# A change to a kernel

A Trainium2 kernel in raw Bass. Each change is traced through the code before it is run; then its result is given, and at the end why.

## The inputs

From the reference program:

~~~python
kernel_name = 'mk_adaln_d2_jaxref_r8_11a483'
~~~

The reference program's inputs, by name, type and shape:

~~~text
L0_attn_inputs: float32 [8, 1024, 128]
L0_attn_Wq: float32 [128, 32]
L0_attn_Wk: float32 [128, 32]
L0_attn_Wvdown: float32 [128, 32]
L0_attn_Wvup: float32 [32, 128]
L0_ffn_Wg: float32 [128, 128]
L0_ffn_bg: float32 [128]
L0_ffn_We: float32 [8, 128, 128]
L0_ffn_be: float32 [8, 128]
L0_c: float32 [8, 128]
L0_wmod: float32 [128, 768]
L1_attn_Wq: float32 [128, 128]
L1_attn_Wk: float32 [128, 128]
L1_attn_Wv: float32 [128, 128]
L1_attn_Wout: float32 [128, 128]
L1_attn_bout: float32 [128]
L1_ffn_W1: float32 [8, 512, 128]
L1_ffn_b1: float32 [8, 512]
L1_ffn_W2: float32 [8, 128, 512]
L1_ffn_b2: float32 [8, 128]
L1_c: float32 [8, 128]
L1_wmod: float32 [128, 768]
~~~

## The kernel

This version passes the check below. Parts that the changes do not touch are left out, as marked.

~~~python
import numpy as np
import concourse.bass as bass
import concourse.mybir as mybir
F32 = mybir.dt.float32
BF16 = mybir.dt.bfloat16
U32 = mybir.dt.uint32
ALU = mybir.AluOpType
ACT = mybir.ActivationFunctionType
AX = mybir.AxisListType
P = 128
B, N, C = 8, 1024, 128
T = N // P
D0 = 32
EXPERTS = 8
HEADS, DH = 16, 8
INTER = 512
KC = INTER // P
BANK = 512
HALVES = N // BANK
QUARTER = BANK // 2
KEPT, LAG, LAG_MOST = 6, 2, 5
# ... lines 22 to 36 left out
VW = DH + 1
COLUMN_TILE = 32
LEAD = 16
PAIRS = B * HEADS // 2
PERIOD = T * HEADS // 2
UNITS = 2 * T
# ... lines 43 to 66 left out
def half_line(half):
    first = 4 * half
# ... lines 69 to 72 left out
    for t in range(first, first + 4):
        out += [(3, ("moe_a", t))] if t > first else []
        out += [(1, ("moe", t))] + ([(1, ("hm", t + 2))] if t < first + 2 else [])
    out += [(1, ("residual", half)), (2, ("stats", 2, half, 0)), (1, ("stats", 2, half, 1)), (1, ("apply", 2, half)), (3, ("channels", 2, half))]
    for w in range(2):
        out += [(2 - w, ("qk1", w, half)), (0, ("parts", w, half))]
    return out + [(1, ("v1", half))]
WEIGHTS_LINE = [(0, ("load_w12",)), (5, ("wout",)), (0, ("w2T",)), (2, ("wff_a",)), (1, ("wff",)), (1, ("x_bias",))]
BACK_LINE = [(0, ("sums_load",)), (6, ("sums",)), (2, ("sums_out",)), (3, ("sums_in",)), (5, ("numerators", 0)), (1, ("numerators", 1)),
# ... lines 82 to 91 stand in the diff
FRONT_FROM, WEIGHTS_FROM, BACK_FROM, LOAD_BEFORE = -200, 90, 132, 11
SWITCH, LIGHT = 0.9, 5.1
def quarters(*stage):
    return [(*stage, half, part) for half in range(2) for part in range(2)]
def lay_out():
    at, filled, busy = {}, set(), {"dve": set(), "act": set()}
# ... lines 98 to 100 left out
        for gap, stage in line:
# ... lines 102 to 116 left out
    for pair in range(HEADS // 2):
# ... lines 118 to 121 left out
    for half in range(HALVES):
# ... lines 123 to 125 left out
ALONE = """
# ... lines 127 to 143 left out
def make_plan():
    first = [(name, *map(int, at)) for name, *at in (words.split() for words in ALONE.split(","))]
    plan, ahead = {}, []
    for (name, n, *more), at in lay_out().items():
        pairs = name in [stage[0] for gap, stage in NM_LINE]
        for b in range(B):
            h, stage = at + 2 * b * PERIOD, (name, b * HEADS // 2 + n if pairs else b, *more)
            if stage in first:
                continue
            if h < -2 * LEAD:
                ahead.append((h, stage))
# ... lines 155 to 161 stand in the diff
        return (len(terms(at[1])) + 3) // 4, True
    if name == "v0":
        return 2, True
    if name == "scores":
        return chunks(at[1])[at[2]][1] / P, True
    if name in ("channels", "channels_b", "transpose_p", "w2T"):
# ... lines 168 to 171 left out
def value_table(plan):
    total = PAIRS * UNITS
    best = {0: (0.0, ())}
    states = []
    for h in range(total + LAG):
        some = [side_work(s) for s in plan.get(h, ())]
        inside, outside = sum(w for w, tiled in some if tiled), sum(w for w, tiled in some if not tiled)
        new = {}
        for left, (cost, at) in best.items():
# ... lines 181 to 187 stand in the diff
                load = inside + outside + 2 * count + SWITCH * ((count > 0 or inside > 0) + (outside > 0))
                sums = cost + max(load, LIGHT) ** 2
                if now not in new or sums < new[now][0]:
                    new[now] = (sums, left, count)
        states.append(new)
        best = {now: (entry[0], ()) for now, entry in new.items()}
    table, now = {}, 0
    for h in range(total + LAG - 1, -1, -1):
        _, left, count = states[h][now]
        table[h], now = count, left
    done = 0
# ... lines 199 to 204 left out
        self.bank, self.filled, self.by, self.emptied, self.before = bank, filled, by, emptied, before
def side_table(first, plan, last):
    table, held, counts, filled = {}, {}, {"act": 0, "dve": 0}, 0
    steps = [s for at in sorted(plan) for s in plan[at]]
    for stages, banks in ((first, 2 * BUFFERS + 1), (steps, 1), (last, 2 * BUFFERS + 1)):
# ... lines 210 to 229 left out
class Engine:
    def __init__(self, e, own):
        self.e, self.own, self.count, self.waited = e, own, 0, {}
    def wait_ge(self, sem, value):
        if value > self.waited.get(sem.name, 0):
            self.waited[sem.name] = value
            self.e.wait_ge(sem, value)
    def tally(self, instruction):
        instruction.then_inc(self.own, 1)
        self.count += 1
        return self.count
SEMAPHORES = """pe_own act_own dve_own pool_own
in_c in_qk in_first in_rest in_x0 in_x1 in_x2 in_x3 be3_in
c_exp c_silu c_transposed cT mod_mm0 mod_mm1 mod gate_mm gate w0_transposed wqkT a0_mm a0 w_transposed wT1 b1T
half_ready two_ones zero_rows low_zero v1_ones pv_zero be_split operands_set ident_bf
side_filled side_act side_dve
up_weights sums0_0 sums0_1 over_sums0_0 over_sums0_1 stats0 stats1 small0 small1 xn0 xn1 stats_attn0 stats_attn1 small_attn0 small_attn1 xn_attn0 xn_attn1 split0_0 split0_1 split1_0 split1_1 later masked nm0 p0 top0 top1 ngmx0 ngmx1 index0 index1 onehot0 onehot1
# ... lines 247 to 253 stand in the diff
    first, plan, last = make_plan()
    values_at = value_table(plan)
    copied_at = {h: units[-1] // UNITS for h, units in values_at.items() if units and units[-1] % UNITS == UNITS - 1}
    side, before_steps = side_table(first, plan, last)
    unit_order, unit_at = unit_table()
    def sb(name, shape, dt=F32):
        return ctx.enter_context(nc.sbuf_tensor(name, shape, dt))
    pv_psum = ctx.enter_context(nc.psum_tensor("pv_psum", [P, BANK], F32))
# ... lines 262 to 265 left out
    ident, tril, iota8 = const_sb[:, 0:P], const_sb[:, P:2 * P], const_sb[:, 2 * P:]
# ... lines 267 to 279 left out
    xs = [sb(f"x{i}", [P, T, C]) for i in range(4)]
# ... lines 281 to 302 left out
    hm = [sb(f"hm{i}", [C, EXPERTS, P]) for i in range(2)]
# ... lines 304 to 306 left out
    v1 = [sb(f"v1_{i}", [P, T, HEADS, VW]) for i in range(2)]
# ... lines 308 to 311 left out
    p0T_first = [p0T[0][:, :, :], p0T[1][:, :, :], spare[:, 2 * (T + 1) * P:3 * (T + 1) * P].rearrange("p (k q) -> p k q", q=P)]
    mx = [sb(f"row_max{i}", [P, 2, T, HALVES]) for i in range(2)]
    nm, nm_r = sb("nm", [P, 2, T]), sb("nm_r", [P, 2, T])
    nm_parts = sb("nm_parts", [P, 2, PARTS, T], BF16)
# ... lines 316 to 321 stand in the diff
    hT_b = sb("hT_b", [C, N])
    st_b, mv_b, sm_b = sb("st_b", [P, T, 6]), sb("mv_b", [P, T, 2]), sb("sm_b", [P, 3, T])
    w1_sb, w2_sb = sb("w1_sb", [P, KC, C]), sb("w2_sb", [C, INTER])
    w2T = sb("w2T", [P, KC, C])
    wmod = [t[:, 0:6 * C].rearrange("p (j c) -> p j c", c=C) for t in (numer, over_sums)]
# ... lines 327 to 332 left out
    wff = sb("wff", [C, 2, C])
    woutb, boutb = sb("woutb", [C, C]), sb("boutb", [P, C])
    products_dram = nc.dram_tensor("products", [2, 2, PRODUCTS, HEADS * DH, N], BF16, kind="Internal").ap()
    masks_dram = nc.dram_tensor("masks_rows", [EXPERTS, N], BF16, kind="Internal").ap()
    attention_dram = nc.dram_tensor("attention", [2, HEADS, VW, N], F32, kind="Internal").ap()
    over_sums_dram = nc.dram_tensor("over_sums_rows", [HEADS, N], F32, kind="Internal").ap()
    def batch_row(b):
        return ident[:, b:b + 1].broadcast_to([P, P])
    def rows(tile):
# ... lines 342 to 344 left out
    def halves(half):
        return slice(4 * half, 4 * half + 4), slice(half * BANK, (half + 1) * BANK)
    def loaded(b):
        return S[f"in_x{b % 4}"], 16 * (b // 4 + 1)
    def operands(g):
# ... lines 350 to 355 stand in the diff
        at = unit_at[kind, n]
        before = unit_order[at - BUFFERS] if at >= BUFFERS else None
        return buffers[at % BUFFERS], before
    def s0_of(b, i):
# ... lines 360 to 368 left out
    def store_parts(queue, b, w, half, some=slice(None)):
        cols = halves(half)[1]
        for r0, r1, part in PART_RUNS[w][some]:
            src = qk1_parts[w][:, part:part + r1 - r0, cols] if w else qk1_parts[w][:, part:part + 1, cols].broadcast_to([P, r1 - r0, BANK])
            dst = products_dram[b % 2, w, r0:r1, :, cols].rearrange("r p n -> p r n")
            queue.dma_start(dst, src).then_inc(S[f"parts{w}"], 16)
    def fetch_operands(queue, g, w):
        b, slot, p0 = g // GROUPS, g % SLOTS, (g % GROUPS) * GROUP
        for of in range(GROUP):
            for hh in range(2):
                head = DH * (2 * (p0 + of) + hh)
                queue.dma_start((q_ops, k_ops)[w][rows_of(hh, K_MAX), slot, of, :],
                                products_dram[b % 2, w, :, head:head + DH, :]).then_inc(S[f"operands{slot}"], 16)
    def rows_of(hh, count):
        return slice(ROW_HALF * hh, ROW_HALF * hh + count)
    def tensor_program():
        e, pe = nc.tensor, Engine(nc.tensor, S["pe_own"])
        def empty(key):
            u = side[key]
            if u.before:
                pe.wait_ge(S["side_" + u.before.by], u.before.emptied)
            return psum[u.bank]
        def emptied(*key):
            u = side[key]
            pe.wait_ge(S["side_" + u.by], u.emptied)
        def tiled(out, weight, moving, start, stop):
            for q in range(0, weight.shape[-1], COLUMN_TILE):
                m = e.matmul(out[q:q + COLUMN_TILE, :], weight[:, q:q + COLUMN_TILE], moving, start=start, stop=stop)
            return m
        def four(v, weight, moving):
            for j in range(4):
                m = tiled(v[:, j * C:(j + 1) * C], weight(j), moving, True, True)
            m.then_inc(S["side_filled"], 1)
# ... lines 402 to 439 left out
            tiled(v, batch_row(b), gate_sb[:, :, :].rearrange("p j c -> p (j c)"), True, True).then_inc(S["side_filled"], 1)
# ... lines 441 to 452 left out
            tiled(v, a0[:, :], hT0[:, halves(half)[1]], True, True).then_inc(S["side_filled"], 1)
# ... lines 454 to 465 left out
            tiled(v[:, 0:w], g0[:, i * P:(i + 1) * P], hT0[:, at:at + w], True, True).then_inc(S["side_filled"], 1)
# ... lines 467 to 499 left out
        def moe_a(b, t):
# ... lines 501 to 504 left out
            pe.wait_ge(S["hm"], b * T + t + 1)
            for k in range(EXPERTS // 2):
                tiled(o, hm[t % 2][:, k, :], we[:, k, :], False, False)
        def moe(b, t):
# ... lines 509 to 512 left out
        def qk1(b, w, half):
            v = empty(("qk1", b, w, half))
            emptied("channels", b, 2, half)
            tiled(v, wT1[:, w, :], hT_f[:, halves(half)[1]], True, True).then_inc(S["side_filled"], 1)
        def v1_stage(b, half):
# ... lines 518 to 520 left out
        def nm_stage(pair):
            v = empty(("nm", pair)).bitcast(BF16)[0:PARTS * 2 * T, 0:P]
            pe.wait_ge(S["nm_split"], pair + 1)
            pe.wait_ge(S["ident_bf"], 1)
            parts = nm_parts[:, :, :, :].rearrange("p h r i -> p (h r i)")
# ... lines 526 to 529 left out
        def w2T_stage(b):
            v = empty(("w2T", b))
            pe.wait_ge(S["w12_in"], 32 * (b + 1))
# ... lines 533 to 535 left out
        def wff_a(b):
# ... lines 537 to 540 left out
        def wff_stage(b):
            v = psum[side["wff", b].bank][:, 0:2 * C]
            for j in range(KC):
                tiled(v[:, C:2 * C], b1T[:, b * KC + j:b * KC + j + 1].broadcast_to([P, P]), w2T[:, j, :], j == 0, False)
            tiled(v[:, C:2 * C], batch_row(b), b2_sb[:, :], False, True).then_inc(S["side_filled"], 1)
        def wout_mm(b, half):
# ... lines 547 to 553 stand in the diff
            transposes(v, xn_b, half)
        def ffn(b, half):
            v = empty(("ffn", b, half))
            emptied("channels_b", b, half)
            emptied("wff", b)
# ... lines 559 to 565 stand in the diff
                pe.wait_ge(S[before[0] + "_done"], before[1] + 1)
            return buffer
        def max_scores(n):
            pair, i, half = n // (2 * T), n // 2 % T, n % 2
            slot, of = pair // GROUP % SLOTS, pair % GROUP
# ... lines 571 to 585 left out
        def values(n):
            pair, kb, half = n // (2 * T), n // 2 % T, n % 2
            b, hp = divmod(pair, HEADS // 2)
            if n % (2 * T) == 0:
                pe.wait_ge(S["pv_zero"], 1)
                pe.wait_ge(S["pv_copied"], pair)
# ... lines 592 to 621 left out
    def scalar_program():
        e, act = nc.scalar, Engine(nc.scalar, S["act_own"])
        def filled(*key):
            act.wait_ge(S["side_filled"], side[key].filled)
            return psum[side[key].bank]
        def four(v):
            return v.rearrange("p (t c) -> p t c", c=C)
# ... lines 629 to 676 left out
        def times_v(b, i):
            v, rows = filled("times_v", b, i), COLUMN_TILE * min(4, len(terms(i)))
# ... lines 679 to 688 left out
        def exp0(b, i):
# ... lines 690 to 694 left out
            if i % 4 == 3:
                tiles = halves(i // 4)[0]
                act.wait_ge(S["low_zero"], 2)
                e.activation(e0[:, tiles], nm0[:, tiles], ACT.Exp, bias=neg[:, :]).then_inc(S[f"sums0_{i // 4}"], 1)
        def transpose_p(b, i, c):
# ... lines 700 to 703 left out
            e.copy(pT[:, some[0]:some[-1] + 1, :].rearrange("p k q -> p (k q)"), v[:, 0:len(some) * P]).then_inc(S["side_act"], 1)
# ... lines 705 to 711 left out
        def onehotT_stage(b, half):
            v, cols = filled("onehotT", b, half), halves(half)[1]
            if b:
                act.wait_ge(S["side_filled"], side["moe", b - 1, 4 * half + 3].filled)
                act.wait_ge(S[f"masks_out{half}"], 16 * b)
            act.wait_ge(S["zero_rows"], 2)
            e.copy(onehotT[0:PARTS * EXPERTS, cols], v.bitcast(BF16)[0:PARTS * EXPERTS, 0:BANK]).then_inc(S["side_act"], 1)
        def moe(b, t):
# ... lines 720 to 723 left out
        def qk1(b, w, half):
            v, cols = filled("qk1", b, w, half), halves(half)[1]
            act.wait_ge(S[f"parts{w}"], 16 * STORES * b)
# ... lines 727 to 731 left out
            e.copy(qk1_rest(w)[:, cols], v).then_inc(S["side_act"], 1)
        def parts(b, w, half):
# ... lines 734 to 736 left out
        def v1_stage(b, half):
            v = filled("v1", b, half)
            act.wait_ge(S["pv_done"], (b - 1) * 2 * PERIOD)
            e.copy(v1[b % 2][:, halves(half)[0], :, 0:DH], v.rearrange("p (t h d) -> p t h d", t=4, d=DH)).then_inc(S["side_act"], 1)
        def nm_stage(pair):
# ... lines 742 to 744 left out
            e.copy(nm_rows[pair % 2][:, :], v).then_inc(S["side_act"], 1)
        def w2T_stage(b):
            v = filled("w2T", b)
            if b:
                act.wait_ge(S["side_filled"], side["wff", b - 1].filled)
            e.copy(w2T[:, :, :].rearrange("p k c -> p (k c)"), v).then_inc(S["side_act"], 1)
        def channels_b(b, half):
            v = filled("channels_b", b, half)
            if b:
                act.wait_ge(S["side_filled"], side["ffn", b - 1, 1].filled)
            e.activation(hT_b[:, halves(half)[1]], v, ACT.Identity, scale=modT[:, 1, 3, b:b + 1], bias=modT[:, 1, 2, b:b + 1]).then_inc(S["side_act"], 1)
        stages = {"gates": gates_stage, "channels": channels, "g0": g0_stage, "v0": v0_stage, "times_v": times_v, "scores": scores, "exp0": exp0,
                  "transpose_p": transpose_p, "gating": gating, "onehotT": onehotT_stage, "moe": moe, "qk1": qk1, "parts": parts, "v1": v1_stage,
                  "nm": nm_stage, "w2T": w2T_stage, "channels_b": channels_b}
        def exps(n):
            if n >= KEPT:
                act.wait_ge(S["pv_done"], n - KEPT + 1)
            act.wait_ge(S["exp_filled"], n + 1)
            act.wait_ge(S["side_filled"], side["times_v", 0, T - 1].filled)
# ... lines 764 to 772 stand in the diff
            if name in stages:
                stages[name](*at)
        for h in range(-2 * LEAD, PAIRS * UNITS + 2):
            if 0 <= h < PAIRS * UNITS:
# ... lines 777 to 785 left out
    def vector_program():
        e, dve = nc.vector, Engine(nc.vector, S["dve_own"])
        def after(instruction):
            dve.wait_ge(dve.own, dve.tally(instruction))
        def filled(*key):
            dve.wait_ge(S["side_filled"], side[key].filled)
            return psum[side[key].bank]
        def four(v):
            return v.rearrange("p (t c) -> p t c", c=C)
# ... lines 795 to 797 left out
        e.memset(low[3 * COLUMN_TILE:P, 1, :], 0.0).then_inc(S["low_zero"], 1)
# ... lines 799 to 810 left out
        def norm_apply(src, xn, sm, half, small, signal):
            dve.wait_ge(*small)
            tiles = halves(half)[0]
# ... lines 814 to 816 left out
        def stats(b, which, half, part):
            if which == 0:
                dve.wait_ge(*loaded(b))
            if which == 1:
                dve.wait_ge(S["side_dve"], side["up", b, half].emptied)
# ... lines 822 to 832 left out
        for half, part in ((0, 0), (0, 1), (1, 0), (1, 1)):
# ... lines 834 to 869 left out
        def parts(b, w, half):
# ... lines 871 to 885 left out
        def up(b, half):
            o, x, tiles = four(filled("up", b, half)), xs[b % 4], halves(half)[0]
# ... lines 888 to 893 left out
        def wg_stage(b, half):
            v = filled("wg", b, half)
            dve.wait_ge(S["side_filled"], side["channels", b, 1, half].filled)
            e.tensor_tensor(xn_f[:, halves(half)[0], :], four(v), bg_rows[:, :].unsqueeze(1).broadcast_to([P, 4, C]), op=ALU.add).then_inc(S["side_dve"], 1)
        def top(b, half, part):
            dve.wait_ge(S["side_dve"], side["wg", b, half].emptied)
            for t in two(half, part):
                m = e.max(top8[:, t, :], xn_f[:, t, :])
            m.then_inc(S[f"top{half}"], 1)
        def index(b, half, part):
            dve.wait_ge(S[f"top{half}"], 2 * b + part + 1)
# ... lines 905 to 907 left out
        def onehot_stage(b, half):
            tiles = halves(half)[0]
# ... lines 910 to 914 left out
            e.tensor_tensor(onehot[:, tiles, :, :], iota8.unsqueeze(1).unsqueeze(1).broadcast_to([P, 4, PARTS, EXPERTS]),
                            eidx_f[:, tiles].unsqueeze(2).unsqueeze(3).broadcast_to([P, 4, PARTS, EXPERTS]), op=ALU.is_equal).then_inc(S[f"onehot{half}"], 1)
        def over_gating(b, half):
            tiles = halves(half)[0]
            dve.wait_ge(S[f"gexp{half}"], b + 1)
            e.reciprocal(gp[:, tiles], gsum[:, tiles]).then_inc(S[f"gp{half}"], 1)
# ... lines 921 to 930 left out
        def hm_stage(b, t):
# ... lines 932 to 935 left out
            if t >= 2:
                dve.wait_ge(S["side_filled"], side["moe", b, t - 2].filled)
            cols = slice(t * P, (t + 1) * P)
            e.tensor_tensor(hm[t % 2][:, :, :], masks[:, :, cols], hT_f[:, cols].unsqueeze(1).broadcast_to([C, EXPERTS, P]),
                            op=ALU.mult).then_inc(S["hm"], 1)
        def residual(b, q):
            if b:
                return
            tiles, x = halves(q)[0], xs[b % 4]
            dve.wait_ge(S["side_act"], side["moe", b, 4 * q + 3].emptied)
            after(e.tensor_tensor(xn_f[:, tiles, :], xn_f[:, tiles, :], gates[b % 3][:, 1, :].unsqueeze(1).broadcast_to([P, 4, C]), op=ALU.mult))
            e.tensor_tensor(x[:, tiles, :], x[:, tiles, :], xn_f[:, tiles, :], op=ALU.add).then_inc(S[f"x2_{q}"], 1)
        def maxima(pair):
            dve.wait_ge(S["max_done"], 2 * T * (pair + 1))
            dve.wait_ge(S["nm_split"], pair)
            e.tensor_reduce(nm[:, :, :], mx[pair % 2][:, :, :, :], axis=AX.X, op=ALU.max, negate=True).then_inc(S["nm"], 1)
        def wff_stage(b):
            v = filled("wff", b)
            dve.wait_ge(S["side_act"], side["gates", b].emptied)
            if b:
                dve.wait_ge(S["side_filled"], side["ffn", b - 1, 1].filled)
                dve.wait_ge(S["x_wff"], b)
            e.tensor_tensor(wff[:, :, :], v[:, 0:2 * C].rearrange("p (j c) -> p j c", c=C),
# ... lines 959 to 978 stand in the diff
                return
            dve.wait_ge(S["side_filled"], side["channels_b", b - 1, half].filled)
# ... lines 981 to 991 stand in the diff
            dve.wait_ge(S["nm"], pair - 1)
            e.tensor_reduce(mx[pair % 2][:, :, i, half], unit("max", n)[0][:, :, :], axis=AX.X, op=ALU.max).then_inc(S["max_done"], 1)
        for name, *at in first:
            if (name, *at) == GATE_AT:
# ... lines 996 to 1009 left out
    def gpsimd_program():
        e, pool = nc.gpsimd, Engine(nc.gpsimd, S["pool_own"])
        def after(instruction):
            pool.wait_ge(pool.own, pool.tally(instruction))
        def norm_small(mv, sm, half, signal):
            tiles = halves(half)[0]
            e.tensor_scalar(sm[:, 0, tiles], mv[:, tiles, 0], -1.0, 0.0, ALU.mult, ALU.add)
            after(e.tensor_scalar(sm[:, 1, tiles], mv[:, tiles, 1], 1.0, EPS, ALU.mult, ALU.add))
            e.tensor_tensor(sm[:, 2, tiles], sm[:, 1, tiles], minus_half[:, tiles], op=ALU.pow).then_inc(signal, 1)
        def norm_apply(src, xn, sm, half, small, signal):
            pool.wait_ge(*small)
            tiles = halves(half)[0]
# ... lines 1022 to 1045 left out
        def gates_stage(b):
# ... lines 1047 to 1050 left out
            e.tensor_tensor(wvub[:, :], wvu[:, :], gates[b % 3][:, 0, :], op=ALU.mult).then_inc(S["up_weights"], 1)
        def sums0(b, half):
            tiles = halves(half)[0]
# ... lines 1054 to 1059 left out
        def parts(b, w, half):
# ... lines 1061 to 1078 left out
        def scores(b, i, c):
# ... lines 1080 to 1084 left out
            if c == len(chunks(i)) - 1:
# ... lines 1086 to 1092 left out
                e.tensor_scalar(rest[:, 0:n], s[:, P:P + n], 0.0, NEG, ALU.is_equal, ALU.mult).then_inc(S["masked"], 1)
        def top(b, half, part):
            if not part:
                return
            tiles = halves(half)[0]
            pool.wait_ge(S[f"top{half}"], 2 * b + 2)
            e.tensor_scalar(ngmx[:, tiles], top8[:, tiles, 0], -1.0, 0.0, ALU.mult, ALU.add).then_inc(S[f"ngmx{half}"], 1)
        def hm_stage(b, t):
# ... lines 1101 to 1105 left out
            pool.wait_ge(S["side_filled"], side["moe", *before].filled)
            cols = slice(t * P, (t + 1) * P)
            e.tensor_tensor(hm[t % 2][:, :, :], masks[:, :, cols], hT_f[:, cols].unsqueeze(1).broadcast_to([C, EXPERTS, P]),
                            op=ALU.mult).then_inc(S["hm"], 1)
        def residual(b, q):
            if b == 0:
                return
            tiles, x = halves(q)[0], xs[b % 4]
            pool.wait_ge(S["side_act"], side["moe", b, 4 * q + 3].emptied)
            after(e.tensor_tensor(xn_f[:, tiles, :], xn_f[:, tiles, :], gates[b % 3][:, 1, :].unsqueeze(1).broadcast_to([P, 4, C]), op=ALU.mult))
            e.tensor_tensor(x[:, tiles, :], x[:, tiles, :], xn_f[:, tiles, :], op=ALU.add).then_inc(S[f"x2_{q}"], 1)
        def nm_split(pair):
            pool.wait_ge(S["nm"], pair + 1)
            if pair:
                pool.wait_ge(S["side_filled"], side["nm", pair - 1].filled)
# ... lines 1121 to 1123 left out
            e.tensor_tensor(nm_parts[:, :, 2, :], nm_r[:, :, :], nm_parts[:, :, 1, :], op=ALU.subtract).then_inc(S["nm_split"], 1)
        def wout_stage(b):
# ... lines 1126 to 1128 left out
            if b:
                pool.wait_ge(S["side_filled"], side["wout_mm", b - 1, 1].filled)
            e.tensor_tensor(woutb[:, :], wT1[:, 3, :], gate[:, 2, :], op=ALU.mult)
            e.tensor_tensor(boutb[:, :], bout_rows[:, :], gate[:, 2, :], op=ALU.mult).then_inc(S["wout"], 1)
        def x_bias(b):
            x = xs[b % 4]
            pool.wait_ge(S["wout"], b + 1)
            for half in range(HALVES):
                pool.wait_ge(*norm("xn", b, 2, half))
            e.tensor_tensor(x[:, :, :], x[:, :, :], rows(boutb[:, :]), op=ALU.add).then_inc(S["x_bias"], 1)
        def numerators(b, half):
            if b == B - 1:
                return
            pool.wait_ge(S["numer_in"], 16 * (b + 1))
# ... lines 1143 to 1148 stand in the diff
            pool.wait_ge(S["stats_b"], 2 * b + half + 1)
            norm_small(mv_b, sm_b, half, S["small_b"])
        def apply_b(b, half):
            if b == B - 1:
                return
            pool.wait_ge(S["a0"], 1)
            if b:
                pool.wait_ge(S["side_filled"], side["channels_b", b - 1, half].filled)
            norm_apply(xs[b % 4], xn_b, sm_b, half, (S["small_b"], 2 * b + half + 1), S["xn_b"])
        def x_wff(b):
            x = xs[b % 4]
            pool.wait_ge(S["side_dve"], side["wff", b].emptied)
# ... lines 1161 to 1167 stand in the diff
        for name, *at in first:
            if name in stages and (name, *at) not in quarters("stats", 0, 0):
                stages[name](*at)
        for h in range(-2 * LEAD, PAIRS * UNITS + 2):
            for name, *at in plan.get(h, ()):
                if name in stages:
# ... lines 1174 to 1177 left out
    def sync_program():
        e, sp = nc.sync, Engine(nc.sync, None)
        def load_x(b):
            if b >= 4:
                sp.wait_ge(S[f"out{b % 2}"], 32 * ((b - 4) // 2 + 1))
            e.dma_start(xs[b % 4][:, :, :], x_in[b].rearrange("(t p) c -> p t c", p=P)).then_inc(S[f"in_x{b % 4}"], 16)
# ... lines 1184 to 1191 left out
        sp.wait_ge(S["zero_rows"], 3)
# ... lines 1193 to 1200 left out
        sp.wait_ge(S["be_split"], 1)
        for j in range(PARTS):
            e.dma_start(be3[j * EXPERTS:(j + 1) * EXPERTS, :], be_parts[:, j, :]).then_inc(S["be3_in"], 16)
        def parts(b, w, half):
            sp.wait_ge(S[f"split{w}_{half}"], b + 1)
            if b >= 2:
                for g in range((b - 1) * GROUPS - GROUPS, (b - 1) * GROUPS):
                    sp.wait_ge(*operands(g))
            store_parts(e, b, w, half, slice(1, None) if (b, w) == (0, 1) else slice(None))
        def masks_out(b, half):
            cols = halves(half)[1]
            sp.wait_ge(S["side_act"], side["onehotT", b, half].emptied)
            sp.wait_ge(S[f"masks_in{half}"], 16 * b)
            e.dma_start(masks_dram[:, cols], onehotT[0:EXPERTS, cols]).then_inc(S[f"masks_out{half}"], 16)
        def masks_load(b, half):
            cols = halves(half)[1]
            sp.wait_ge(S[f"masks_out{half}"], 16 * (b + 1))
            if b:
                sp.wait_ge(S["hm"], (b - 1) * T + 4 * half + 4)
            e.dma_start(masks[:, :, cols], masks_dram[:, cols].unsqueeze(0).broadcast_to([C, EXPERTS, BANK])).then_inc(S[f"masks_in{half}"], 16)
        def load_operands(g):
            sp.wait_ge(S["operands_set"], 2)
            if g >= SLOTS:
                sp.wait_ge(S["exp_filled"], 2 * T * GROUP * (g - SLOTS + 1))
            for w in range(2):
                sp.wait_ge(S[f"parts{w}"], 16 * STORES * (g // GROUPS + 1))
                fetch_operands(e, g, w)
        def nm_stage(pair):
            buf, slot, of = pair % 2, pair // GROUP % SLOTS, pair % GROUP
            sp.wait_ge(S["side_act"], side["nm", pair].emptied)
            for hh in range(2):
# ... lines 1232 to 1238 stand in the diff
                sp.wait_ge(S["numer_in"], 16 * (b - 1))
                sp.wait_ge(S["sums_in"], 16 * (b - 1))
            for hh in range(2):
                for part in range(2):
                    q = 32 * (2 * hh + part)
                    dst = attention_dram[b % 2, 2 * hp + hh, :, :].rearrange("r (h p c) -> p r h c", h=HALVES, p=2)
                    e.dma_start(dst[part], o_sb[q:q + VW, :].rearrange("r (h c) -> r h c", h=HALVES)).then_inc(S["attention_out"], 16)
        def load_w12(b):
            if b:
                sp.wait_ge(S["side_filled"], side["wff", b - 1].filled)
            sp.wait_ge(S["wT1"], 1)
            sp.wait_ge(S["gate"], 1)
# ... lines 1251 to 1279 stand in the diff
                stages[name](*at)
        load_operands(0)
        load_x(2)
        load_x(3)
        for h in range(-2 * LEAD, PAIRS * UNITS + 2):
            g, within = divmod(h + 2 * LEAD + LOAD_BEFORE, UNITS * GROUP)
# ... lines 1286 to 1295 left out
        for half in range(2):
            sp.wait_ge(S[f"out{half}"], 32 * (B // 2))
            sp.wait_ge(S[f"parts{half}"], 16 * STORES * B)
# ... lines 1299 to 1321 left out
~~~

## The check

Each version is built for the chip and then run in the instruction-level simulator with its race detector on. The run must end, and the outputs must be finite and agree with the reference within bounds. A version can fail by a data race, a semaphore race, a deadlock, NaN or inf, wrong values, a read of memory that it has not written, or a refusal by the build. The simulator fills memory that was never written with NaN and refuses most reads of bytes that still belong to an earlier tile. The race detector takes semaphore waits and drains, with what follows from them, as order. Queue order serves between TensorE's matmuls and transposes, except in the row-tile case below; on another engine it does not order a compute instruction's write after an earlier compute instruction's read, whatever the distance. It also counts as data races, when nothing orders them, two engines on one PSUM bank and 32-partition quadrant, reads included; two matmuls from different row tiles of one tiling mode into one bank and quadrant; and two Pool instructions in which different Q7 cores both read or both write the same 16 partitions, the cores being counted from each operand's start partition. A wait on an engine's compute instruction covers its earlier compute instructions. Most reads of SBUF or PSUM bytes last written under another tensor's name are refused, padding included.

## Change 1, to the kernel above

~~~diff
--- before.py
+++ after.py
@@ -82,10 +82,18 @@
              (2, ("wout_mm", 0)), (3, ("wout_mm", 1)), (1, ("stats_b", 0, 0)), (1, ("stats_b", 0, 1)), (1, ("stats_b", 1, 0)),
              (2, ("apply_b", 0)), (1, ("stats_b", 1, 1)), (1, ("apply_b", 1)), (1, ("x_wff",)), (3, ("channels_b", 0)), (2, ("ffn", 0)),
              (1, ("channels_b", 1)), (2, ("ffn", 1))]
+STRAIGHT = (HEADS // 2 - 2, HEADS // 2 - 1)
+LAST_BESIDE = [(-26, ("last_weights",)), (-26, ("sums_load",)), (-22, ("sums",)), (-20, ("sums_out",)), (-19, ("sums_in",)),
+               (-14, ("last_sums", 0, 0)), (-13, ("last_sums", 0, 1)), (-12, ("spread", 0, 0)), (-11, ("spread", 0, 1)),
+               (-10, ("last_wout", 0, 0)), (-9, ("last_wout", 0, 1)), (-8, ("numerators", 0)), (-7, ("numerators", 1)),
+               (-6, ("wout_mm", 0)), (-5, ("wout_mm", 1))]
+LAST_LINE = [("last_sums", 1, 0), ("last_sums", 1, 1), ("spread", 1, 0), ("spread", 1, 1), ("last_wout", 1, 0), ("stats_b", 0, 0), ("stats_b", 0, 1),
+             ("last_wout", 1, 1), ("stats_b", 1, 0), ("stats_b", 1, 1), ("apply_b", 0), ("apply_b", 1), ("x_wff_half", 0),
+             ("x_wff_half", 1), ("channels_b", 0), ("ffn", 0), ("channels_b", 1), ("ffn", 1)]
 NM_LINE = [(0, ("maxima",)), (1, ("nm_split",)), (5, ("nm",))]
 EMPTIED_BY = {"gates": "act", "channels": "act", "g0": "act", "v0": "act", "scores": "act", "transpose_p": "act",
               "times_v": "act", "up": "dve", "wg": "dve", "onehotT": "act", "moe": "act", "qk1": "act", "v1": "act",
-              "w2T": "act", "wff": "dve", "wout_mm": "dve", "channels_b": "act", "ffn": "dve", "nm": "act"}
+              "w2T": "act", "wff": "dve", "last_sums": "dve", "spread": "dve", "wout_mm": "dve", "last_wout": "dve", "channels_b": "act", "ffn": "dve", "nm": "act"}
 ZERO_TEST_ON_DVE = 2
 ON_DVE = {"stats", "softmax", "up", "wg", "top", "index", "onehot", "over_gating", "wff", "wout_mm", "stats_b", "ffn", "maxima"}
 ON_ACT = {"exp0", "gating"} | {name for name, by in EMPTIED_BY.items() if by == "act"} - {"nm"}
@@ -155,7 +163,9 @@
             elif b < B - 1 or stage[0] not in [stage[0] for gap, stage in BACK_LINE]:
                 plan.setdefault(h, []).append(stage)
     first += [stage for h, stage in sorted(ahead, key=lambda some: some[0])]
-    return first, plan, [(s[0], B - 1, *s[1:]) for gap, s in BACK_LINE]
+    for at, (name, *more) in LAST_BESIDE:
+        plan.setdefault(PAIRS * UNITS + at, []).append((name, B - 1, *more))
+    return first, plan, [(s[0], B - 1, *s[1:]) for s in LAST_LINE]
 def side_work(stage):
     name, *at = stage
     if name == "times_v":
@@ -181,7 +191,7 @@
             for count in range(3):
                 now = left + (h < total) - count
                 done = min(h + 1, total) - now
-                if not max(0, min(LAG, total + LAG - 1 - h)) <= now + max(0, LAG - 1 - h) or now > LAG_MOST or done - count < 0:
+                if not max(0, min(LAG, total + LAG - 1 - h)) <= now + max(0, LAG - 1 - h) or now > min(LAG_MOST, max(LAG, total + LAG - 1 - h)) or done - count < 0:
                     continue
                 if count == 2 and (done - 1) % UNITS == 0:
                     continue
@@ -247,7 +257,7 @@
 masks_out0 masks_out1 masks_in0 masks_in1 hm gexp0 gexp1 gp0 gp1 x2_0 x2_1 parts0 parts1
 max_filled max_done exp_filled exp_done pv_done pv_copied attention_out operands0 operands1 operands2 operands3
 nm nm_split maxima0 maxima1
-w12_in wout x_bias sums_in numer_in recip over_sums_out over_sums_in numer stats_b small_b xn_b x_wff out0 out1""".split()
+w12_in wout x_bias sums_in numer_in recip over_sums_out over_sums_in numer stats_b small_b xn_b x_wff last_zero last_weights out0 out1""".split()
 def build(nc, ctx, x_in, Wq0, Wk0, Wvdown, Wvup, Wg, bg, We, be, c0, wmod0,
           Wq1, Wk1, Wv1, Wout, bout, W1, b1, W2, b2, c1, wmod1, consts, select, out):
     S = {name: ctx.enter_context(nc.semaphore(name)) for name in SEMAPHORES}
@@ -316,6 +326,9 @@
     nm_rows = [sb(f"nm_rows{i}", [PARTS * 2 * T, P], BF16) for i in range(2)]
     o_sb = sb("o_sb", [P, BANK])
     numer = sb("numer", [HEADS * DH, N])
+    last_weights = [hm[0][:, 2 * i:2 * i + 2, :] for i in range(2)]
+    last_over = hm[0][:, 4, 0:32].rearrange("p (i h k q) -> p i h k q", i=2, h=HALVES, k=2)
+    last_numer = [hm[1][:, 4 * i:4 * i + 4, :].rearrange("p k q -> p (k q)") for i in range(2)]
     sums = sb("sums", [HEADS * T, P])
     over_sums = sb("over_sums", [HEADS * DH, N])
     xn_b = sb("xn_b", [P, T, C])
@@ -350,6 +363,11 @@
         return S[f"operands{g % SLOTS}"], 4 * GROUP * 16 * (g // SLOTS + 1)
     def maxima_in(pair):
         return S[f"maxima{pair % 2}"], 2 * 16 * (pair // 2 + 1)
+    def copies_of(i, half):
+        return PAIRS + half if i else PAIRS - 1
+    def heads_of(b):
+        heads = HEADS if b < B - 1 else HEADS - 2 * len(STRAIGHT)
+        return slice(0, heads), slice(0, DH * heads)
     def norm(name, b, which, half):
         return (S[f"{name}{half}"], 2 * b + which) if which else (S[f"{name}_attn{half}"], b + 1)
     def unit(kind, n):
@@ -547,7 +565,32 @@
             v = empty(("wout_mm", b, half))
             pe.wait_ge(S["numer"], 2 * b + half + 1)
             pe.wait_ge(S["wout"], b + 1)
-            four(v, lambda j: numer[:, (4 * half + j) * P:(4 * half + j + 1) * P], woutb[:, :])
+            rows = heads_of(b)[1]
+            four(v, lambda j: numer[rows, (4 * half + j) * P:(4 * half + j + 1) * P], woutb[rows, :])
+        def last_sums(b, i, half):
+            v = empty(("last_sums", b, i, half))
+            pe.wait_ge(S["pv_copied"], copies_of(i, half))
+            for k in range(2):
+                at = half * QUARTER + k * P
+                m = e.matmul(v[:, 4 * k:4 * k + 4], o_sb[:, at:at + P], ident[:, DH::COLUMN_TILE], start=True, stop=True)
+            m.then_inc(S["side_filled"], 1)
+        def spread(b, i, half):
+            v = empty(("spread", b, i, half))
+            emptied("last_sums", b, i, half)
+            for k in range(2):
+                for j in range(4):
+                    q = COLUMN_TILE * j
+                    m = e.matmul(v[q:q + COLUMN_TILE, k * P:(k + 1) * P], last_over[:, i, half, k, j:j + 1].broadcast_to([P, COLUMN_TILE]), ident, start=True, stop=True)
+            m.then_inc(S["side_filled"], 1)
+        def last_wout(b, i, half):
+            v = empty(("last_wout", b, i, half))
+            emptied("spread", b, i, half)
+            pe.wait_ge(S["last_weights"], 128)
+            for part in range(2):
+                for k in range(2):
+                    at, j = half * QUARTER + k * P, 2 * part + k
+                    m = tiled(v[:, j * C:(j + 1) * C], last_numer[i][:, at:at + P], last_weights[i][:, part, :], True, True)
+            m.then_inc(S["side_filled"], 1)
         def channels_b(b, half):
             v = empty(("channels_b", b, half))
             pe.wait_ge(S["xn_b"], 2 * b + half + 1)
@@ -559,7 +602,7 @@
             four(v, lambda j: hT_b[:, (4 * half + j) * P:(4 * half + j + 1) * P], wff[:, 0, :])
         stages = {"gates": gates_stage, "channels": channels, "g0": g0_stage, "v0": v0_stage, "scores": scores, "transpose_p": transpose_p,
                   "times_v": times_v, "up": up, "wg": wg_stage, "onehotT": onehotT_stage, "moe_a": moe_a, "moe": moe,
-                  "qk1": qk1, "v1": v1_stage, "nm": nm_stage, "w2T": w2T_stage, "wff_a": wff_a, "wff": wff_stage, "wout_mm": wout_mm, "channels_b": channels_b, "ffn": ffn}
+                  "qk1": qk1, "v1": v1_stage, "nm": nm_stage, "w2T": w2T_stage, "wff_a": wff_a, "wff": wff_stage, "wout_mm": wout_mm, "last_sums": last_sums, "spread": spread, "last_wout": last_wout, "channels_b": channels_b, "ffn": ffn}
         def buffer_of(kind, n):
             buffer, before = unit(kind, n)
             if before:
@@ -764,9 +807,16 @@
             e.activation(p_sb[n % KEPT][:, :, :], unit("exp", n)[0][:, :, :], ACT.Exp).then_inc(S["exp_done"], 1)
         def copy_values(pair):
             act.wait_ge(S["pv_done"], UNITS * (pair + 1))
-            act.wait_ge(S["attention_out"], 64 * pair)
+            act.wait_ge(S["attention_out"], 64 * min(pair, PAIRS - len(STRAIGHT)))
             act.wait_ge(S["be3_in"], PARTS * 16)
-            e.copy(o_sb[:, :], pv_psum[:, :]).then_inc(S["pv_copied"], 1)
+            if pair == PAIRS - 1:
+                act.wait_ge(S["side_dve"], side["spread", B - 1, 0, 1].emptied)
+            if pair < PAIRS - 1:
+                e.copy(o_sb[:, :], pv_psum[:, :]).then_inc(S["pv_copied"], 1)
+                return
+            for half in range(HALVES):
+                cols = slice(half * QUARTER, (half + 1) * QUARTER)
+                e.copy(o_sb[:, cols], pv_psum[:, cols]).then_inc(S["pv_copied"], 1)
         for name, *at in first:
             if (name, *at) in early:
                 early[name, *at]()
@@ -959,20 +1009,39 @@
                             gates[b % 3][:, 3, :].unsqueeze(1).broadcast_to([P, 2, C]), op=ALU.mult).then_inc(S["side_dve"], 1)
         def sums_stage(b):
             dve.wait_ge(S["sums_in"], 16 * (b + 1))
-            e.reciprocal(sums[:, :], sums[:, :]).then_inc(S["recip"], 1)
+            rows = slice(0, T * heads_of(b)[0].stop)
+            e.reciprocal(sums[rows, :], sums[rows, :]).then_inc(S["recip"], 1)
         def numerators(b, half):
             if b < B - 1:
                 return
             dve.wait_ge(S["numer_in"], 16 * (b + 1))
             dve.wait_ge(S["over_sums_in"], 16 * (b + 1))
-            cols = halves(half)[1]
-            e.tensor_tensor(numer[:, cols], numer[:, cols], over_sums[:, cols], op=ALU.mult).then_inc(S["numer"], 1)
+            rows, cols = heads_of(b)[1], halves(half)[1]
+            e.tensor_tensor(numer[rows, cols], numer[rows, cols], over_sums[rows, cols], op=ALU.mult).then_inc(S["numer"], 1)
+        def last_sums(b, i, half):
+            v = filled("last_sums", b, i, half)
+            dve.wait_ge(S["side_filled"], side["moe", b, T - 2].filled)
+            e.reciprocal(last_over[:, i, half, :, :].rearrange("p k q -> p (k q)"), v[:, 0:8]).then_inc(S["side_dve"], 1)
+        def spread(b, i, half):
+            v, cols = filled("spread", b, i, half), slice(half * QUARTER, (half + 1) * QUARTER)
+            dve.wait_ge(S["side_filled"], side["moe", b, T - 1].filled)
+            e.tensor_tensor(last_numer[i][:, cols], o_sb[:, cols], v[:, 0:QUARTER], op=ALU.mult).then_inc(S["side_dve"], 1)
+        def last_wout(b, i, half):
+            v, x, tiles = filled("last_wout", b, i, half), xs[b % 4], halves(half)[0]
+            dve.wait_ge(S["x_bias"], b + 1)
+            dve.wait_ge(S["side_dve"], side["wout_mm", b, half].emptied if i else 0)
+            e.tensor_tensor(x[:, tiles, :], four(v), x[:, tiles, :], op=ALU.add).then_inc(S["side_dve"], 1)
+        def x_wff_half(b, half):
+            x, tiles = xs[b % 4], halves(half)[0]
+            dve.wait_ge(S["side_dve"], side["wff", b].emptied)
+            dve.wait_ge(S["xn_b"], 2 * b + half + 1)
+            after(e.tensor_tensor(x[:, tiles, :], x[:, tiles, :], wff[:, 1, :].unsqueeze(1).broadcast_to([P, 4, C]), op=ALU.add))
         def wout_mm(b, half):
             v, x, tiles = filled("wout_mm", b, half), xs[b % 4], halves(half)[0]
             dve.wait_ge(S["x_bias"], b + 1)
             e.tensor_tensor(x[:, tiles, :], four(v), x[:, tiles, :], op=ALU.add).then_inc(S["side_dve"], 1)
         def stats_b(b, half, part):
-            dve.wait_ge(S["side_dve"], side["wout_mm", b, half].emptied)
+            dve.wait_ge(S["side_dve"], side[("wout_mm", b, half) if b < B - 1 else ("last_wout", b, 1, half)].emptied)
             norm_stats(xs[b % 4], st_b, mv_b, half, part, S["stats_b"])
         def apply_b(b, half):
             if b < B - 1:
@@ -981,11 +1050,12 @@
             norm_apply(xs[b % 4], xn_b, sm_b, half, (S["small_b"], 2 * b + half + 1), S["xn_b"])
         def ffn(b, half):
             v, x, tiles = filled("ffn", b, half), xs[b % 4], halves(half)[0]
-            dve.wait_ge(S["x_wff"], b + 1)
+            if b < B - 1:
+                dve.wait_ge(S["x_wff"], b + 1)
             e.tensor_tensor(x[:, tiles, :], four(v), x[:, tiles, :], op=ALU.add).then_inc(S["side_dve"], 1)
         stages = {"stats": stats, "apply": apply, "parts": parts, "softmax": softmax, "up": up, "wg": wg_stage,
                   "top": top, "index": index, "onehot": onehot_stage, "over_gating": over_gating, "maxima": maxima, "later": later, "hm": hm_stage, "residual": residual, "wff": wff_stage,
-                  "sums": sums_stage, "numerators": numerators, "wout_mm": wout_mm, "stats_b": stats_b, "apply_b": apply_b, "ffn": ffn}
+                  "sums": sums_stage, "numerators": numerators, "wout_mm": wout_mm, "last_sums": last_sums, "spread": spread, "last_wout": last_wout, "stats_b": stats_b, "apply_b": apply_b, "x_wff_half": x_wff_half, "ffn": ffn}
         def row_max(n):
             pair, i, half = n // (2 * T), n // 2 % T, n % 2
             dve.wait_ge(S["max_filled"], n + 1)
@@ -1143,6 +1213,9 @@
             pool.wait_ge(S["over_sums_in"], 16 * (b + 1))
             cols = halves(half)[1]
             e.tensor_tensor(numer[:, cols], numer[:, cols], over_sums[:, cols], op=ALU.mult).then_inc(S["numer"], 1)
+        def last_weights_stage(b):
+            pool.wait_ge(S["side_filled"], side["moe", b, T - 2].filled)
+            e.memset(hm[0][:, 0:4, :], 0.0).then_inc(S["last_zero"], 1)
         def stats_b(b, half, part):
             if not part:
                 return
@@ -1161,7 +1234,7 @@
             pool.wait_ge(S["xn_b"], 2 * b + 2)
             e.tensor_tensor(x[:, :, :], x[:, :, :], rows(wff[:, 1, :]), op=ALU.add).then_inc(S["x_wff"], 1)
         stages = {"gates": gates_stage, "sums0": sums0, "stats": stats, "apply": apply, "parts": parts, "later": later, "scores": scores,
-                  "top": top, "hm": hm_stage, "residual": residual, "nm_split": nm_split, "wout": wout_stage, "x_bias": x_bias, "numerators": numerators,
+                  "top": top, "hm": hm_stage, "residual": residual, "nm_split": nm_split, "last_weights": last_weights_stage, "wout": wout_stage, "x_bias": x_bias, "numerators": numerators,
                   "stats_b": stats_b, "apply_b": apply_b, "x_wff": x_wff}
         for v in (be3[:, :], onehotT[:, :], b2_sb[:, :], gate_sb[:, :, :]):
             e.memset(v, 0.0).then_inc(S["zero_rows"], 1)
@@ -1232,7 +1305,17 @@
                 at = ROW_HALF * hh + K_MAX
                 dst = q_ops[at:at + PARTS, slot, of, :].rearrange("r (i q) -> r i q", q=P)
                 e.dma_start(dst, nm_rows[buf][PARTS * T * hh:PARTS * T * (hh + 1), :]).then_inc(S[f"maxima{buf}"], 16)
+        def last_weights_load(b):
+            sp.wait_ge(S["wout"], b + 1)
+            sp.wait_ge(S["last_zero"], 1)
+            for i, hp in enumerate(STRAIGHT):
+                for hh in range(2):
+                    for part in range(2):
+                        q, head = COLUMN_TILE * (2 * hh + part), DH * (2 * hp + hh)
+                        e.dma_start(last_weights[i][q:q + DH, part, :], woutb[head:head + DH, :]).then_inc(S["last_weights"], 16)
         def values_out(pair):
+            if pair - PAIRS + HEADS // 2 in STRAIGHT:
+                return
             b, hp = divmod(pair, HEADS // 2)
             sp.wait_ge(S["pv_copied"], pair + 1)
             if b >= 2:
@@ -1251,29 +1334,32 @@
             e.dma_start(w1_sb[:, :, :], W1[b].rearrange("(k o) c -> o k c", o=P)).then_inc(S["w12_in"], 16)
             e.dma_start(w2_sb[:, :], W2[b]).then_inc(S["w12_in"], 16)
         def sums_load(b):
-            sp.wait_ge(S["attention_out"], 64 * (b + 1) * HEADS // 2)
+            sp.wait_ge(S["attention_out"], 64 * (b * HEADS + heads_of(b)[0].stop) // 2)
             if b:
                 sp.wait_ge(S["side_filled"], side["wout_mm", b - 1, 1].filled)
                 sp.wait_ge(S["over_sums_out"], 16 * b)
             sp.wait_ge(S["gate"], 1)
             sp.wait_ge(S["mod"], 2)
-            e.dma_start(sums[:, :], attention_dram[b % 2, :, DH, :].rearrange("h (i q) -> h i q", q=P)).then_inc(S["sums_in"], 16)
-            e.dma_start(numer[:, :], attention_dram[b % 2, :, 0:DH, :]).then_inc(S["numer_in"], 16)
+            heads, rows = heads_of(b)
+            e.dma_start(sums[0:T * heads.stop, :], attention_dram[b % 2, heads, DH, :].rearrange("h (i q) -> h i q", q=P)).then_inc(S["sums_in"], 16)
+            e.dma_start(numer[rows, :], attention_dram[b % 2, heads, 0:DH, :]).then_inc(S["numer_in"], 16)
         def sums_out(b):
             sp.wait_ge(S["recip"], b + 1)
             sp.wait_ge(S["over_sums_in"], 16 * b)
-            e.dma_start(over_sums_dram.rearrange("h (i q) -> (h i) q", q=P), sums[:, :]).then_inc(S["over_sums_out"], 16)
+            heads = heads_of(b)[0]
+            e.dma_start(over_sums_dram[heads, :].rearrange("h (i q) -> (h i) q", q=P), sums[0:T * heads.stop, :]).then_inc(S["over_sums_out"], 16)
         def sums_in(b):
             sp.wait_ge(S["over_sums_out"], 16 * (b + 1))
             sp.wait_ge(S["numer"], 2 * b)
-            e.dma_start(over_sums[:, :], over_sums_dram.unsqueeze(1).broadcast_to([HEADS, DH, N])).then_inc(S["over_sums_in"], 16)
+            heads, rows = heads_of(b)
+            e.dma_start(over_sums[rows, :], over_sums_dram[heads, :].unsqueeze(1).broadcast_to([heads.stop, DH, N])).then_inc(S["over_sums_in"], 16)
         def ffn(b, half):
             tiles = halves(half)[0]
             sp.wait_ge(S["side_dve"], side["ffn", b, half].emptied)
             e.dma_start(out[b].rearrange("(t p) c -> p t c", p=P)[:, tiles, :], xs[b % 4][:, tiles, :]).then_inc(S[f"out{b % 2}"], 16)
             if half and b + 4 < B:
                 load_x(b + 4)
-        stages = {"parts": parts, "masks_out": masks_out, "masks_load": masks_load, "nm": nm_stage, "load_w12": load_w12, "sums_load": sums_load,
+        stages = {"parts": parts, "masks_out": masks_out, "masks_load": masks_load, "nm": nm_stage, "load_w12": load_w12, "last_weights": last_weights_load, "sums_load": sums_load,
                   "sums_out": sums_out, "sums_in": sums_in, "ffn": ffn}
         for name, *at in first:
             if name in stages:
~~~

### Trace

1. The diff, in order.
- Constants: `STRAIGHT` = (6, 7). `LAST_BESIDE` puts stages of batch 7 at h = 998 to 1019, since `PAIRS * UNITS` = 64·16 = 1024. `LAST_LINE` replaces the old tail. `EMPTIED_BY` gains three names, all "dve".
- `make_plan` appends these; `value_table` narrows the lag near the end.
- Two semaphores are added, `last_zero` and `last_weights`.
- Views: `last_weights` and `last_over` in `hm[0]`, `last_numer` in `hm[1]`.
- PE: `wout_mm` on K = 96 for batch 7; new `last_sums`, `spread`, `last_wout`.
- ACT: `copy_values` changes its waits and splits pair 63 in two.
- DVE: partial `sums` and `numerators`, four new stages, and changed waits in `stats_b` and `ffn`.
- Pool: a memset of `hm[0][:, 0:4, :]`.
- SP: eight small loads, `values_out` skipping two pairs, and shorter sums transfers.

2. Does the new lag bound leave the table without a state? At h = 1022, `min(LAG_MOST, max(LAG, total + LAG - 1 - h))` is 3; from 1023 on it is 2. The lower bounds at 1023, 1024 and 1025 are 2, 1 and 0. The path 2, 1, 0 with one value per step satisfies both. At h = 1024 and 1025 `done - count` stays positive. The table can finish.

3. `hm` reuse. `last_weights[i]` is k = 2i, 2i+1, so k = 0 to 3, exactly what Pool clears. `last_over` is k = 4, columns 0 to 31; 2·2·2·4 = 32 fits. `last_numer[i]` is `hm[1]` k = 4i to 4i+3, 512 columns. The last readers of `hm[0]` are `moe_a` and `moe` with t = 6, and of `hm[1]` those with t = 7. Pool and DVE wait for `side["moe", b, T - 2].filled` before writing `hm[0]`; `spread` waits for `T - 1` before writing `hm[1]`. Batch 7 is the last, so nobody refills them. The names stay hm0 and hm1, so the rule on another tensor's bytes is not touched.

4. `last_weights` values. SP waits `wout` ≥ 8 and `last_zero` ≥ 1, then for i = 0, hh = 0, part = 0 copies rows 96:104 of `woutb` to partitions 0:8, part 0. The last trip is i = 1, hh = 1, part = 1: rows 120:128 to partitions 96:104. Eight DMAs give 128, the value PE awaits. Every other row is zero, so the sums row and padding add nothing if they are finite. The padding in `o_sb` comes from `pv_psum`, whose `pv_zero` guard is waited on at each pair start; `e.copy` covers all 128 rows.

5. `last_sums` numbers. `ident[:, DH::COLUMN_TILE]` is columns 8, 40, 72, 104. With `o_sb[:, at:at + P]` stationary, `v[m, 4k + j]` = `o_sb[8 + 32j, at + m]`, the sums row of each quadrant. DVE takes the reciprocal of `v[:, 0:8]`, all written. The second `start=True` clears written-bits, not data, as the Trainium skill's PSUM page states. `spread` multiplies the broadcast reciprocal column by `ident`: row q+m, column n holds over[n]. Four column tiles and two k fill all of `v[:, 0:QUARTER]`.

6. `last_wout` index. Output tile j = 2·part + k. `values_out` maps columns as half·512 + part·256 + c, and `at = half * QUARTER + k * P` gives c = 128k, so token tile 4·half + 2·part + k. It matches `halves(half)`.

7. `o_sb` lifetime. Pairs up to 61 are stored: 62·64 = 3968 increments. Copy 62 waits `64 * min(62, 62)` = 3968, the full count. Copy 63 waits for `spread` (7, 0, 1) emptied on DVE; that stage follows PE's `last_sums` reads through `side_filled`, and DVE's own earlier reads. `pv_copied` reaches 63 after pair 62, then 64 and 65; `copies_of` gives 63, 64, 65. The second half-copy writes columns 256:512 while PE reads 0:256: disjoint.

8. Does PE at h = 1010 wait for a copy whose values PE issues later? `last_sums` (7, 0, 0) needs values up to unit 1007. At lag 2 these are issued by h = 1009. But `LAG_MOST` would allow lag 5 there, with only 1006 done after h = 1010, and PE would then wait on itself. The dynamic program decides. Steps 1010 to 1015 carry new side work and the steps from 996 to 1009 carry little; two values at once cost 2·2 + 0.9 = 4.9, below `LIGHT` = 5.1, so catching up is free. Entering the busy steps at the smallest lag suits the quadratic cost if the new stages have weight. Their weight and the order within a step lie in lines left out. This stays open as a possible deadlock, not one shown.

9. Earlier waits at h = 998. `sums_load` needs 64·(112 + 12)/2 = 3968. Unit 991 of pair 61 is issued by h = 996 even at lag 5, so its store precedes. For b < 7 the expression equals the old one. `wout` ≥ 8 is Pool's stage near h = 991, and the memset sits at 998 before the load. DVE's `sums` at 1002, SP's `sums_out` and `sums_in` at 1004 and 1005, and `numerators` at 1016 run forward.

10. Partial shapes. `sums[0:96]`, `numer[0:96]` and `over_sums[0:96]` are loaded, inverted, multiplied and read over the same 96 rows; the matmul takes `numer[rows]` and `woutb[rows]`, K = 96 from partition 0. `over_sums_dram[heads]` has 12 rows on both sides. `numer` counts 14 from Pool, then 15 and 16.

11. Order of additions to x. `last_wout` i = 0 waits `side_dve` ≥ 0, that is nothing, and DVE's `wout_mm` reads the same x tiles without its own wait. Is it a race? Beside the loop there is one side bank (`(steps, 1)`), so PE's `empty` for `wout_mm` (7, 0) follows the emptying of `last_wout` (7, 0, 1), and DVE waits for that fill. The chain orders both halves. For i = 1 the wait names `wout_mm` emptied. `stats_b` then waits `last_wout` (7, 1, half).

12. The tail. `x_wff_half` waits `xn_b` 15 or 16, so the norm has read x, and its `after` makes DVE wait for it before `ffn` reads x. Pool's `x_wff` is not called for batch 7, and `ffn` drops that wait there. `last_sums`, `spread` and `last_wout` with i = 1 use other slices of `hm[0]` and `hm[1]` than i = 0, and PE and DVE walk `LAST_LINE` in the same order. The buffer banks reused in the tail depend on `side_table` lines left out.

13. Weighing. Values, counts and lifetimes close. The riskiest access is the overwrite of `o_sb` by pair 63, closed by `act.wait_ge(S["side_dve"], side["spread", B - 1, 0, 1].emptied)`. The remaining doubt is the lag at h = 1010, a possible deadlock. The forecast is that the version passes.

Verdict before the run: it passes the check (chance of passing: 77 in 100).

### Result

The version passed the check.

## Why change 1 passed

A near version failed with a semaphore race:

~~~text
SemaphoreRace: PE (I-17188) waits for semaphore $216 last_weights >= 64, which can be met by SP (I-29785) (incremented it to 16), SP (I-29786) (incremented it to 32), SP (I-29787) (incremented it to 48), SP (I-29788) (incremented it to 64) and also by SP (I-29789) (incremented it to 80), SP (I-29790) (incremented it to 96), SP (I-29791) (incremented it to 112), SP (I-29792) (incremented it to 128): on hardware the wait may pass after either.
~~~

From that version to this one:

~~~diff
--- before.py
+++ after.py
@@ -586,5 +586,5 @@
             v = empty(("last_wout", b, i, half))
             emptied("spread", b, i, half)
-            pe.wait_ge(S["last_weights"], 64 * (i + 1))
+            pe.wait_ge(S["last_weights"], 128)
             for part in range(2):
                 for k in range(2):
@@ -808,5 +808,5 @@
         def copy_values(pair):
             act.wait_ge(S["pv_done"], UNITS * (pair + 1))
-            act.wait_ge(S["attention_out"], 64 * pair)
+            act.wait_ge(S["attention_out"], 64 * min(pair, PAIRS - len(STRAIGHT)))
             act.wait_ge(S["be3_in"], PARTS * 16)
             if pair == PAIRS - 1:
~~~

The easiest break was PE's wait on `last_weights`. `last_weights_load` starts eight DMAs, each with `.then_inc(S["last_weights"], 16)`, and nothing makes SP wait between them. Only the total, 8·16 = 128, shows that all have landed, and `pe.wait_ge(S["last_weights"], 128)` asks for exactly that.

The near version waited for `64 * (i + 1)`. For i = 0 that is 64, meant as the four loads of `last_weights[0]`. The message says that 64 can be met by SP's I-29785 to I-29788 and also by I-29789 to I-29792. The loads for i = 1 could fill the count while a load for i = 0 is still in flight. The deciding rule comes from the message. The Trainium skill's DMA page agrees: DMAs sharing one semaphore can fill each other's counts, and completion is not in issue order.

The other differing line guards a second fault, not run. `values_out` returns early for pairs 62 and 63, so `attention_out` ends at 62·64 = 3968. `64 * pair` at pair 63 asks for 4032, which never comes. `min(pair, PAIRS - len(STRAIGHT))` caps the wait at 3968, and the wait for `side["spread", B - 1, 0, 1].emptied` protects `o_sb` from copy 63.

On a chip. No chip run of this version is shown, and a pass in the simulator leaves that open.

The trace in hindsight. The forecast was right. Step 4 decided it by matching eight DMAs to the 128 that PE awaits, though it did not say that a partial count would race; step 7 closed the capped `attention_out` wait at 3968. Step 8 left the lag at h = 1010 as a possible deadlock, resting on side weights in left-out lines; the pass shows that the built schedule does not deadlock there. Step 12 left the tail's banks to lines of `side_table` not printed; the run reported no fault there.

To carry over. When a change puts several unordered DMAs on one semaphore, check that every wait counts each one that is ordered neither after that wait nor after the increments it counts. When it skips some of a stream's stores, recount later waits against the total still reached.
